# A change to a kernel

A Trainium2 kernel in raw Bass. Each change is traced through the code before it is run; then its result is given, and at the end why.

## The inputs

From the reference program:

~~~python
kernel_name = 'mk_conv_attn_hybrid_d4_conv_nchw256_r2_570b21'
~~~

The reference program's inputs, by name, type and shape:

~~~text
x: float32 [4, 128, 32, 32]
L0_conv_Wq: float32 [128, 128]
L0_conv_Wk: float32 [128, 128]
L0_conv_Wv: float32 [128, 128]
L0_conv_bq: float32 [128]
L0_conv_bk: float32 [128]
L0_conv_bv: float32 [128]
L1_conv_dw_w: float32 [3, 128, 1, 3, 3]
L1_conv_dw_b: float32 [3, 128]
L1_conv_pw_w: float32 [3, 384, 128]
L1_conv_pw_b: float32 [3, 384]
L1_conv_pos_w: float32 [3, 128, 1, 3, 3]
L1_conv_pos_b: float32 [3, 128]
L1_conv_fusion_w: float32 [128, 384]
L1_conv_fusion_b: float32 [128]
L2_attn_WQ: float32 [128, 128]
L2_attn_WK: float32 [128, 128]
L2_attn_WV: float32 [128, 128]
L2_ffn_gate_w: float32 [128, 16]
L2_ffn_gate_b: float32 [16]
L2_ffn_w1: float32 [16, 128, 256]
L2_ffn_w2: float32 [16, 128, 256]
L2_ffn_w3: float32 [16, 256, 128]
L3_attn_edge_index: int32 [2, 32768]
L3_attn_edge_attr: float32 [32768, 3]
L3_attn_Wq: float32 [128, 128]
L3_attn_bq: float32 [128]
L3_attn_Wk: float32 [128, 128]
L3_attn_bk: float32 [128]
L3_attn_Wv: float32 [128, 128]
L3_attn_bv: float32 [128]
L3_attn_Wo: float32 [128, 128]
L3_attn_bo: float32 [128]
L3_attn_We: float32 [3, 8]
L3_attn_be: float32 [8]
L3_ffn_router_w: float32 [8, 128]
L3_ffn_w1: float32 [8, 128, 128]
L3_ffn_b1: float32 [8, 128]
L3_ffn_w2: float32 [8, 128, 128]
L3_ffn_b2: float32 [8, 128]
~~~

## The kernel

This version passes the check below. Parts that the changes do not touch are left out, as marked.

~~~python
import struct
from contextlib import ExitStack
import concourse.bass as bass
from concourse import mybir
F32 = mybir.dt.float32
BF16 = mybir.dt.bfloat16
U16 = mybir.dt.uint16
U32 = mybir.dt.uint32
I32 = mybir.dt.int32
ALU = mybir.AluOpType
ACT = mybir.ActivationFunctionType
AX = mybir.AxisListType
P = 128
B, C, H, W = 4, 128, 32, 32
N = H * W
TILES = B * N // P
HEADS, HD = 8, 16
SLOT = 32
Q_PART = (0, 0, 1, 1, 0, 2)
K_PART = (0, 1, 0, 1, 2, 0)
STACK = len(Q_PART) * HD
TWO_ONES = struct.unpack("<f", struct.pack("<I", 0x3F803F80))[0]
class Stage(ExitStack):
    def __init__(self, nc):
        super().__init__()
        self.nc, self.sems = nc, []
# ... lines 27 to 31 left out
        for sem in self.sems:
# ... lines 33 to 35 left out
class Chain:
    def __init__(self, eng, sem, base=0):
        self.eng, self.sem, self.base, self.n = eng, sem, base, 0
# ... lines 39 to 51 left out
class Machine:
    def __init__(self, nc, ctx, ins):
        self.nc, self.ctx, self.ins = nc, ctx, ins
        self.xc = self.sb("x_channels", [P, B, N], F32)
        self.tt = self.xc[:].rearrange("p b (t c) -> p (b t) c", c=C)
        self.xnT = self.sb("normalised_channels", [P, B, N], F32)
        self.ident = self.sb("ident", [P, P], F32)
        self.identb = self.sb("identb", [P, P], BF16)
        self.sums_out, self.sums_in, self.inverse_out, self.inverse_in, self.gathered = (
            nc.alloc_semaphore(x) for x in ("sums_out", "sums_in", "inverse_out", "inverse_in", "gathered"))
        self.rounds = 0
        self.scattered, self.fetched = nc.alloc_semaphore("scattered"), [nc.alloc_semaphore(f"fetched{i}") for i in range(8)]
    def sb(self, name, shape, dt, ctx=None):
        return (ctx or self.ctx).enter_context(self.nc.sbuf_tensor(name, shape, dt))
    def psum(self, name, shape, ctx):
        return ctx.enter_context(self.nc.psum_tensor(f"{name}_bank", shape, F32))
    def sem(self, name, ctx):
        return ctx.semaphore(name)
# ... lines 70 to 87 left out
def group_norm(m, name, out_of, eps=1e-5):
    nc = m.nc
    with Stage(nc) as ctx:
        sb = lambda n, s, dt=F32: m.sb(f"{name}_{n}", s, dt, ctx)
        group, stats, mv, moments = sb("group", [P, P]), sb("stats", [P, B * 2, 6]), sb("mv", [P, B, 2]), sb("moments", [P, 2, B])
        gm, rstd, tmp, epsb = sb("gm", [P, 2, B]), sb("rstd", [P, B]), sb("tmp", [P, B]), sb("eps", [P, 1])
        ps = m.psum(f"{name}_ps", [P, 2 * B], ctx)
# ... lines 95 to 109 left out
        def _(dve):
# ... lines 111 to 128 left out
            for b in range(B):
                src, dst = out_of(b)
                last = dve.tensor_scalar(dst, src, gm[:, 0, b:b + 1], rstd[:, b:b + 1], ALU.subtract, ALU.mult)
            step(last)
def token_norm(m, name, keep=None, collected=None, eps=1e-5):
    nc = m.nc
    G = 4
    GROUPS = TILES // G
    with Stage(nc) as ctx:
        sb = lambda n, s, dt=F32: m.sb(f"{name}_{n}", s, dt, ctx)
# ... lines 139 to 142 left out
        ps = [m.psum(f"{name}_ps{i}", [P, G * P], ctx) for i in range(2)]
# ... lines 144 to 204 left out
def one_head_attention(m, name, wq, wk, wv, bq, bk, bv, scale, causal, routed=None):
    nc = m.nc
    T = N // P
    with Stage(nc) as ctx:
        sb = lambda n, s, dt=F32: m.sb(f"{name}_{n}", s, dt, ctx)
# ... lines 210 to 212 left out
        neg, rows, inv = sb("neg", [P, T]), sb("rows", [P, T]), sb("inv", [P, T])
        prob, probT = [sb(f"prob{i}", [P, N]) for i in range(2)], [sb(f"probT{i}", [P, T, P]) for i in range(2)]
# ... lines 215 to 217 left out
        t_ps = m.psum(f"{name}_t", [P, T, P], ctx)
        o_ps = m.psum(f"{name}_o", [P, 512], ctx)
# ... lines 220 to 222 left out
        S = {x: m.sem(f"{name}_{x}", ctx) for x in names}
        zeros = sb("zeros", [P, STEP_TILES * C]) if routed else None
        zeroed, cleared = m.sem(f"{name}_zeroed", ctx), m.sem(f"{name}_cleared", ctx)
# ... lines 226 to 249 left out
        def _(pe):
# ... lines 251 to 266 left out
            def attend(b, further):
                pe.wait_ge(S["qk_kept"], 2 * b + 2)
                def scores(t):
# ... lines 270 to 292 left out
                for t in range(T):
                    pe.wait_ge(S["masked" if causal else "exped"], b * T + t + 1)
# ... lines 295 to 317 left out
        def _(act):
            act.wait_ge(S["loaded"], 16 * (4 if causal else 6))
            def scale_out(b, t):
# ... lines 321 to 324 left out
                act.activation(out[t % 2][:], o_ps[:, 0:C], ACT.Copy, scale=inv[:, t:t + 1]).then_inc(S["scaled"], 1)
            def keep_turned(b, t):
# ... lines 327 to 329 left out
                act.activation(probT[t % 2][:, 0:width(t) // P, :], t_ps[:, 0:width(t) // P, :], ACT.Copy).then_inc(S["turn_kept"], 1)
            def keep_projection(b, i):
                to = (q, k)[i]
                act.wait_ge(S["qk_made"], 2 * b + 1 + i)
                if causal:
                    act.activation(to[:], s_ps[i][:], ACT.Copy).then_inc(S["qk_kept"], 1)
                else:
                    act.activation(to[:], s_ps[i][:], ACT.Identity, bias=bqk[:, i:i + 1]).then_inc(S["qk_kept"], 1)
            def attend(b, further):
                def exponentials(t):
# ... lines 340 to 342 left out
                    if causal:
                        act.activation(prob[t % 2][:, 0:width(t)], s_ps[t % 2][:, 0:width(t)], ACT.Exp, bias=neg[:, t:t + 1], scale=scale).then_inc(S["exped"], 1)
                    else:
                        act.activation(prob[t % 2][:], s_ps[t % 2][:], ACT.Exp, bias=neg[:, t:t + 1], accum_out=rows[:, t:t + 1]).then_inc(S["exped"], 1)
# ... lines 347 to 363 left out
        def _(dve):
# ... lines 365 to 370 left out
            with dve.Fori(0, B) as b:
                step = Chain(dve, S["dve"], b * PER)
                dve.wait_ge(S["v_made"], b + 1)
                if causal:
                    dve.tensor_copy(v[:], t_ps[:]).then_inc(S["v_kept"], 1)
                else:
                    dve.tensor_tensor(v[:], t_ps[:], bvb[:].rearrange("p (o c) -> p o c", o=1).broadcast_to((P, T, C)), ALU.add).then_inc(S["v_kept"], 1)
                def maximum(t):
                    dve.wait_ge(S["scored"], b * T + t + 1)
                    if causal:
                        step(dve.tensor_reduce(neg[:, t:t + 1], s_ps[t % 2][:], AX.X, ALU.max))
                        dve.tensor_scalar(neg[:, t:t + 1], neg[:, t:t + 1], -scale, None, ALU.mult).then_inc(S["maxed"], 1)
                    else:
                        dve.tensor_reduce(neg[:, t:t + 1], s_ps[t % 2][:], AX.X, ALU.max, negate=True).then_inc(S["maxed"], 1)
# ... lines 385 to 389 left out
                def mask(t):
                    dve.wait_ge(S["exped"], b * T + t + 1)
                    pr, n = prob[t % 2], width(t)
                    step(dve.tensor_tensor(pr[:, n - P:n], pr[:, n - P:n], tril[:], ALU.mult))
                    dve.scalar_tensor_tensor(out=pr[:, 0:n], in0=s_ps[t % 2][:, 0:n], scalar=0.0, in1=pr[:, 0:n], op0=ALU.not_equal,
                                             op1=ALU.mult, accum_out=rows[:, t:t + 1]).then_inc(S["masked"], 1)
                def invert(t):
# ... lines 397 to 400 left out
                    else:
                        dve.reciprocal(inv[:, t:t + 1], rows[:, t:t + 1]).then_inc(S["inverted"], 1)
# ... lines 403 to 406 left out
                for t in range(T):
                    if causal and t + 1 < T:
                        mask(t + 1)
                    if not causal:
# ... lines 411 to 413 left out
                        dve.tensor_copy(probT[t % 2][:], t_ps[:]).then_inc(S["turn_kept"], 1)
# ... lines 415 to 424 left out
                assert step.n == PER, step.n
def turn_activations(m, name, out=None):
    nc = m.nc
    G = 4
    with Stage(nc) as ctx:
        ps = [m.psum(f"{name}_ps{i}", [P, G * P], ctx) for i in range(4)]
# ... lines 431 to 433 left out
        GROUPS = TILES // G
        @block.tensor
        def _(pe):
            for g in range(GROUPS):
                if g >= 4:
                    pe.wait_ge(taken, g - 3)
                for t in range(G):
                    last = pe.transpose(ps[g % 4][:, t * P:(t + 1) * P], m.tt[:, g * G + t, :], m.ident[:])
                last.then_inc(turned, 1)
        @block.vector
        def _(dve):
            for g in range(GROUPS):
                dve.wait_ge(turned, g + 1)
                dve.tensor_copy(flat_x[:, g * G * P:(g + 1) * G * P], ps[g % 4][:]).then_inc(taken, 1)
        if out is not None:
# ... lines 449 to 454 left out
class HeadScratch:
    def __init__(self, nc, name, n):
        self.together = n <= 256
        shape = [3, P, B, n] if self.together else [B, 3, P, n]
        self.q, self.k = (nc.dram_tensor(f"{name}_{x}_parts", shape, BF16, kind="Internal").ap() for x in "qk")
# ... lines 460 to 471 stand in the diff
    KB = STACK + (3 if bias_parts is not None else 0)
    KM = KB + 3
    whole = scratch.together
    NBUF = B if whole else 1
    LB = min(B, 512 // n) if whole else 1
# ... lines 477 to 493 stand in the diff
            wide = [sb("wide", [P, 2 * n])]
        else:
            spread, inverse, wide = sb("spread", [P, SUMS]), sb("inverse", [P, SUMS]), [sb(f"wide{i}", [P, n]) for i in range(2)]
            sums_dram = nc.dram_tensor(f"{name}_sums_d", [4, n], F32, kind="Internal").ap()
            inverse_dram = nc.dram_tensor(f"{name}_inverse_d", [4, n], F32, kind="Internal").ap()
# ... lines 499 to 507 stand in the diff
        held, held_pe, held_dve, norm_step = (m.sem(f"{name}_{x}", ctx) for x in ("held", "held_pe", "held_dve", "norm"))
        inverted, divided = m.sem(f"{name}_inverted", ctx), m.sem(f"{name}_divided", ctx)
        sums_out, sums_in, inverse_out, inverse_in, rounds = m.sums_out, m.sums_in, m.inverse_out, m.inverse_in, m.rounds
        zeroed, ahead_loaded = m.sem(f"{name}_zeroed", ctx), m.sem(f"{name}_ahead_loaded", ctx)
        if not whole:
            m.rounds += 2 * B - 1
        block = ctx.enter_context(nc.Block())
        def query(b, rows, s, h, j, start, size):
            off = (((s * NH + h) * 4 + j) * NBUF + (b if whole else 0)) * CH + start
            return qs[rows, off:off + size]
        def key(b, rows, s, j, start, size):
            off = ((4 * s + j) * NBUF + (b if whole else 0)) * n + start
            return ks[rows, off:off + size]
        def behind(b, k, lag):
            back, place = divmod(k - lag, SLOTS)
            if isinstance(b, int) and not 0 <= b + back < B:
                return None, place
            return b + back, place
        def over(b):
            return isinstance(b, int) and b == B
        def first_use(b):
            return (0, 0) if isinstance(b, int) and b == 0 else (b * NUSES - 1, 1)
        def over_batches(eng, emit):
            emit(0, SLOTS)
            if whole:
                for b in range(1, B):
                    emit(b, SLOTS)
            else:
# ... lines 536 to 545 stand in the diff
            def load_qk(b, s, loaded):
# ... lines 547 to 568 stand in the diff
                for part in range(3):
                    if whole:
                        to = qs[KB + part:KB + part + 1, :].rearrange("o (g n) -> o g n", g=8)[:, 4 * c:4 * c + 4, b * n:(b + 1) * n]
                        for t in range(TQ):
                            sp.dma_start(to[:, :, t * TN:(t + 1) * TN], mrows[r][t:UC:TQ, part, :]).then_inc(row_loaded[r], 16)
                    else:
# ... lines 575 to 583 stand in the diff
                        rows(b, c)
            else:
                for s in range(2):
                    load_qk(0, s, qk_loaded[s])
                    if s == 0:
                        sp.wait_ge(cleared, 2)
                        if bias_parts is not None:
                            sp.dma_start(ks[STACK:KB, :], bias_parts.rearrange("l h n -> l (h n)")).then_inc(biased, 16)
                    load_v(0, s)
                for g in range(2 * B):
                    b, s = g // 2, g % 2
                    rows(b, s * NH)
                    if 1 <= g < 2 * B - 1:
                        sp.wait_ge(scored, 4 * g * NH * T)
                        load_qk((g + 1) // 2, (g + 1) % 2, qk_loaded[(g + 1) % 2])
                    for h in range(1, NH):
                        rows(b, s * NH + h)
# ... lines 601 to 606 stand in the diff
        def _(pe):
            if bias_parts is not None:
                pe.wait_ge(biased, 16)
            def wait(sem, value):
                if isinstance(value, int) and value <= 0:
                    return
                if TN < P:
                    hold(pe, sem, value, held_pe)
                else:
                    pe.wait_ge(sem, value)
            def emit(b, slots):
                done = first_use(b)
                uses = [0]
                def bank():
# ... lines 621 to 636 stand in the diff
                    ps = bank()[:].bitcast(BF16)
# ... lines 638 to 651 stand in the diff
                    if place % (NH * T) == 0:
# ... lines 653 to 685 stand in the diff
            if not whole:
                def divide_half(b, s):
                    done = 2 * b + s + 1
                    half = out[:, s, bass.ds(b, 1), :].rearrange("p o n -> p (o n)")
                    hold(pool, kept, b * CPB + (s + 1) * NH, held)
                    pool.dma_start(sums_dram, out[HD:P:SLOT, s, bass.ds(b, 1), :].rearrange("p o n -> p (o n)")).then_inc(sums_out, 16)
# ... lines 692 to 696 left out
                    pool.dma_start(wide[s][:], inverse_dram.rearrange("h (o n) -> h o n", o=1).broadcast_to((4, SLOT, n))).then_inc(inverse_in, 16)
# ... lines 698 to 705 left out
        def _(act):
            def emit(b, slots):
                for k in range(slots):
                    of, place = behind(b, k, LAG)
                    if of is None:
                        continue
# ... lines 712 to 721 stand in the diff
            def emit(b, slots):
                step = Chain(dve, dve_step, b * CPB * 3)
                done = first_use(b)
                uses = [0]
                def bank():
                    dve.wait_ge(first_made, done[0] + uses[0] + 1)
# ... lines 728 to 734 stand in the diff
                    dve.wait_ge(rows_ready, b * CPB + c + 1)
                def keep_rows(of, c):
                    ps = bank()[:].bitcast(BF16)
                    dve.tensor_copy(mrows[(of * CPB + c if whole else c) % NROW][:].rearrange("a b c -> a (b c)"), ps[0:UC, 0:3 * TN]).then_inc(first_used, 1)
                    dve.wait_ge(first_used, done[0] + uses[0])
                    dve.sem_inc(rows_made, 1)
                def keep_output(of, c):
                    s, h = c // NH, c % NH
                    dve.wait_ge(mixed, of * SLOTS + (c + 1) * T)
                    to = out[:, s, bass.ds(of, 1), h * CH:(h + 1) * CH].rearrange("p o n -> p (o n)")
                    dve.tensor_copy(to, o_ps[:, 0:CH]).then_inc(kept, 1)
                def divide(of):
                    hold(dve, kept, (of + 1) * CPB, held_dve)
# ... lines 748 to 750 left out
                    for s in range(2):
                        last = dve.stream_shuffle(sums[:, s], batch[:, s], [HD + r % HD for r in range(SLOT)])
# ... lines 753 to 758 left out
                def divide_chunk(of, c):
                    s, h = c // NH, c % NH
                    hold(dve, kept, of * CPB + c + 1, held_dve)
                    part, sums = out[:, s, of, h * CH:(h + 1) * CH], wide[1][:, 0:CH]
                    normed = Chain(dve, norm_step, 3 * h)
                    normed(dve.stream_shuffle(sums, part, [HD + r % HD for r in range(SLOT)]))
                    normed(dve.reciprocal(sums, sums))
                    normed(dve.tensor_tensor(part, part, sums, ALU.mult))
                def invert(of, s):
                    dve.wait_ge(sums_in, (rounds + 2 * of + s + 1) * 16)
# ... lines 769 to 775 stand in the diff
                        keep_rows(turned, place // T)
                    if not over(b) and k % T == T - 1:
                        rows_of(k // T)
                    of, place = behind(b, k, LAG + 1)
                    if of is not None and place % T == T - 1:
                        keep_output(of, place // T)
                        if whole and place == SLOTS - 1:
                            divide(of)
                        if not whole and over(b) and place // T >= NH:
                            divide_chunk(of, place // T)
                    if not whole:
                        of, place = behind(b, k, LAG + 4)
                        last_half = over(b) and place == SLOTS - 1
                        if of is not None and place % (NH * T) == NH * T - 1 and not last_half:
                            invert(of, place // (NH * T))
            over_batches(dve, emit)
def head_inputs(m, name, n, scratch, wq, wk, wv, bq, bk, bv, k_scale=1.0, padded=None, taps=None):
    nc = m.nc
    TN, size = min(P, n), int(n ** 0.5)
    together = scratch.together
    rounds = 1 if together else B
    one, room = n, n
# ... lines 798 to 800 left out
    CH = min(512, n)
    T, NC = n // TN, n // CH
    with Stage(nc) as ctx:
        sb = lambda nm, s, dt=F32: m.sb(f"{name}_{nm}", s, dt, ctx)
        src, pos, shared, sums = (sb(x, [P, n // one * room]) if taps is not None or x == "src" else None for x in ("src", "pos", "shared", "tap_sums"))
        wqk, wvp, bqk, bvp = sb("wqk", [P, 2, C]), sb("wvp", [P, 8, SLOT]), sb("bqk", [P, 2]), sb("bvp", [P, 8, SLOT])
        v = sb("values", [TN, 2, T * HEADS * SLOT])
        SHARED = 5
        OWN = 9 - SHARED
        product = [sb(f"product{i}", [P, n // one * room]) if taps is not None else None for i in range(2)]
        tapped, pos_made, shared_added, pos_added = (m.sem(f"{name}_{z}", ctx) for z in ("tapped", "pos_made", "shared_added", "pos_added"))
        x, rest, parts = [sb(f"x{i}", [P, n]) for i in range(2)], [sb(f"rest{i}", [P, n]) for i in range(2)], [sb(f"parts{i}", [P, 2, 3 * n], BF16) for i in range(2)]
# ... lines 813 to 820 left out
        def _(sp):
# ... lines 822 to 826 left out
            sp.dma_start(wvp[:, :, 0:HD], wv.rearrange("c (h d) -> c h d", d=HD)).then_inc(loaded, 16)
            sp.dma_start(bvp[:, :, 0:HD], bv.rearrange("(o h d) -> o h d", o=1, d=HD).broadcast_to((P, HEADS, HD))).then_inc(loaded, 16)
            for b in range(rounds):
                sp.wait_ge(stored, b * 48 + 96)
                for i, dram in enumerate((scratch.q, scratch.k)):
                    sp.wait_ge(split, 2 * b + i + 1)
                    sp.dma_start(scratch.batch(dram, b).rearrange("l p n -> p l n"), parts[i][:, b % 2, :].rearrange("p (l n) -> p l n", l=3)).then_inc(stored, 16)
                sp.wait_ge(taken, b + 2)
                to, values = (scratch.v.rearrange("b p t c -> p b (t c)"), v[:, 0, :].rearrange("p (b c) -> p b c", b=B)) if together else (
                    scratch.v[b], v[:, b % 2, :].rearrange("p (t c) -> p t c", t=T))
                sp.dma_start(to, values).then_inc(stored, 16)
            sp.wait_ge(stored, (rounds + 2) * 48)
        def part(b, i, level):
            return parts[i][:, bass.ds(b % 2, 1), level * n:(level + 1) * n].rearrange("p o n -> p (o n)")
        def window(b, i):
            if together:
                rows = B * (size + 2) - 2
# ... lines 844 to 868 left out
        def _(act):
            def place(b):
                for i in range(SHARED):
                    if i == 0:
                        act.activation(image(shared), window(b, 0), ACT.Identity, bias=taps[:, 1, 9:10], scale=taps[:, 1, 0:1]).then_inc(pos_made, 1)
                    else:
                        if i >= 3:
                            act.wait_ge(shared_added, (SHARED - 1) * b + i - 2)
                        act.activation(image(product[i % 2]), window(b, i), ACT.Copy, scale=taps[:, 1, i:i + 1]).then_inc(pos_made, 1)
            def cast_batch(b, further):
# ... lines 879 to 882 left out
                for i in range(2):
                    act.wait_ge(qk_kept, 2 * b + 3 + i)
                    act.activation(part(b, i, 0), x[i][:], ACT.Copy).then_inc(cast, 1)
                if taps is None and further:
                    act.wait_ge(v_made, b + 1)
                    act.activation(src[:], at(m.xnT, b + 1), ACT.Copy).then_inc(staged, 1)
                for i in range(2):
                    act.wait_ge(left, 2 * b + i + 1)
                    act.activation(part(b, i, 1), rest[i][:], ACT.Copy).then_inc(cast, 1)
# ... lines 892 to 894 left out
            else:
                act.activation(src[:], m.xnT[:, 0, :], ACT.Copy).then_inc(staged, 1)
            over_batches(act, cast_batch)
        @block.tensor
        def _(pe):
# ... lines 900 to 904 left out
            with pe.Fori(0, rounds) as b:
                pe.wait_ge(staged, b + 1)
                pe.wait_ge(qk_kept, 2 * b + 2)
                for i in range(2):
                    for c in range(NC):
                        pe.matmul(qk_ps[i][:, c * CH:(c + 1) * CH], wqk[:, i, :], chunk(c), start=True, stop=True).then_inc(qk_made, 1)
# ... lines 911 to 915 left out
        def _(dve):
            dve.sem_inc(taken, 1)
            dve.sem_inc(stored, 96)
            def convolve(b, i):
# ... lines 920 to 922 left out
                else:
                    dve.wait_ge(tapped, b * 8 + i)
                    dve.scalar_tensor_tensor(out=image(sums if i < 8 else src), in0=window(b, i), scalar=weight, in1=image(sums), op0=ALU.mult, op1=ALU.add).then_inc(tapped if i < 8 else staged, 1)
            def split_batch(b, further):
# ... lines 927 to 954 left out
                to = v[:, bass.ds(b % 2, 1), :].rearrange("p o (t c) -> p (o t) c", t=T)
# ... lines 956 to 968 left out
class Picks:
    def __init__(self, m, ctx, name, n_experts):
        self.one_hot = [m.sb(f"{name}_pick{i}", [P, TILES, n_experts], F32, ctx) for i in range(2)]
        self.weight = m.sb(f"{name}_weight", [P, TILES, 2], F32, ctx)
        self.slots = [m.sb(f"{name}_slots{i}", [P, TILES], U32, ctx) for i in range(2)]
def route(m, name, n_experts, gate, gate_bias, picks, combine=None, combineT=None):
    nc = m.nc
    E = n_experts
    with Stage(nc) as ctx:
        sb = lambda nm, s, dt=F32: m.sb(f"{name}_{nm}", s, dt, ctx)
# ... lines 979 to 981 left out
        ps = m.psum(f"{name}_ps", [P, TILES, E], ctx)
        dT_ps = [m.psum(f"{name}_d{i}", [P, 512], ctx) for i in range(2)] if combineT is not None else None
        loaded, made, counted, compared, exped, combined, turned, taken, dve_step = (
# ... lines 985 to 1046 left out
ROUTED_TILES = 2 * TILES + 16
STEP_TILES = 40
class Routed:
    def __init__(self, m, ctx):
        rows = (ROUTED_TILES + STEP_TILES) * P
        self.x = m.nc.dram_tensor("routed_x", [rows, C], F32, kind="Internal").ap()
        self.y = m.nc.dram_tensor("routed_y", [ROUTED_TILES * P, C], F32, kind="Internal").ap()
        self.tile_expert = m.sb("tile_expert", [1, ROUTED_TILES], I32, ctx)
def clear_routed(sp, pool, routed, zeros, zeroed, cleared):
    if pool is not None:
        pool.memset(zeros[:], 0.0).then_inc(zeroed, 1)
    if sp is not None:
        sp.wait_ge(zeroed, 1)
        rows = routed.x.rearrange("(k p r) c -> k p (r c)", p=P, r=STEP_TILES)
# ... lines 1061 to 1063 left out
def edge_bias(m, name, ctx, targets, attributes, we, be, bias_parts):
    nc = m.nc
    EDGES = targets.shape[0]
    CHUNK, KEYS = 8192, N // P
    CHUNKS = EDGES // CHUNK
    sb = lambda nm, s, dt=F32: m.sb(f"{name}_{nm}", s, dt, ctx)
# ... lines 1070 to 1072 left out
    place, miss, best, found, index = sb("place", [P, CHUNKS, KEYS]), sb("miss", [P, CHUNKS, KEYS]), sb("best", [P, KEYS]), sb("found", [P, KEYS]), sb("index", [P, KEYS], U32)
    rows, rowsT, wb = sb("rows", [P, KEYS, 4]), sb("rowsT", [4, N]), sb("wb", [4, HEADS])
    bias, rest, parts = sb("bias", [HEADS, N]), sb("rest", [HEADS, N]), sb("parts", [HEADS, 3, N], BF16)
    ps, b_ps = m.psum(f"{name}_ps", [P, N], ctx), m.psum(f"{name}_b", [P, N], ctx)
    dram = nc.dram_tensor(f"{name}_targets", [EDGES], U16, kind="Internal").ap()
# ... lines 1078 to 1149 left out
class ExpertWeights:
    def __init__(self, m, ctx, n_experts, hidden, w1, w2, w3):
        self.hidden, self.chunks = hidden, hidden // P
        self.w12, self.w3 = m.sb("expert_w12", [P, n_experts, 2 * hidden], F32, ctx), m.sb("expert_w3", [P, n_experts, self.chunks, C], F32, ctx)
        self.dram = w1, w2, w3
    def load(self, sp, loaded):
        w1, w2, w3 = self.dram
        sp.dma_start(self.w12[:, :, 0:self.hidden], w1.rearrange("e c h -> c e h")).then_inc(loaded, 16)
        sp.dma_start(self.w12[:, :, self.hidden:], w2.rearrange("e c h -> c e h")).then_inc(loaded, 16)
        sp.dma_start(self.w3[:], w3.rearrange("e (k h) c -> h e k c", k=self.chunks)).then_inc(loaded, 16)
def dispatch_tokens(m, name, picks, routed, xn, weights, beside):
    nc = m.nc
    E = picks.one_hot[0].shape[2]
    with Stage(nc) as ctx:
        beside_sync, beside_prepare, beside_gpsimd, beside_vector, beside_tensor = beside(ctx)
        weights_loaded = m.sem(f"{name}_weights_loaded", ctx)
        sb = lambda nm, s, dt=F32: m.sb(f"{name}_{nm}", s, dt, ctx)
        before, ones = sb("before", [P, P]), sb("ones", [P, P])
        both, total, scan = sb("both", [P, TILES, E]), sb("total", [P, TILES, E]), [sb(f"scan{i}", [P, TILES, E]) for i in range(2)]
# ... lines 1169 to 1202 left out
        def _(dve):
# ... lines 1204 to 1216 left out
            base, slot = scan[now], scan[1 - now]
# ... lines 1218 to 1244 left out
def routed_experts(m, name, n_experts, weights, routed):
# ... lines 1246 to 1249 left out
    with Stage(nc) as ctx:
        sb = lambda nm, s, dt=F32: m.sb(f"{name}_{nm}", s, dt, ctx)
# ... lines 1252 to 1254 left out
        x_ps, h_ps, t_ps, y_ps = ([m.psum(f"{name}_{x}{i}", [P, 512], ctx) for i in range(2)] for x in ("xp", "hp", "tp", "yp"))
# ... lines 1256 to 1358 left out
def gelu_experts(m, name, n_experts, w1, b1, w2, b2, combine, combineT, xn):
    nc = m.nc
    E, TG = n_experts, 4
    GROUPS = TILES // TG
    with Stage(nc) as ctx:
        sb = lambda nm, s, dt=F32: m.sb(f"{name}_{nm}", s, dt, ctx)
# ... lines 1365 to 1367 left out
        o_ps = [m.psum(f"{name}_o{i}", [P, 512], ctx) for i in range(2)]
        b_ps = m.psum(f"{name}_b", [P, 512], ctx)
        loaded, staged, opened, made, mixed, biased, bias_added, added = (
# ... lines 1371 to 1411 left out
        def _(dve):
# ... lines 1413 to 1416 left out
            def add_group(g, further):
                group = m.tt[:, bass.ds(g * TG, TG), :]
# ... lines 1419 to 1437 left out
class Ahead:
    def __init__(self, plain, padded):
        self.plain, self.padded = plain, padded
        self.loads = len(plain) + 8 * len(padded)
    def clear(self, pool, zeroed):
        for to, _ in self.padded:
            pool.memset(to[:], 0.0).then_inc(zeroed, 1)
    def load(self, sp, zeroed, loaded):
        for to, dram in self.plain:
            sp.dma_start(to, dram).then_inc(loaded, 16)
        sp.wait_ge(zeroed, len(self.padded))
        for to, rows in self.padded:
            for half in range(2):
                for j in range(4):
                    first = half * 64 + j * HD
                    sp.dma_start(to[j * SLOT:j * SLOT + HD, half, :], rows[first:first + HD, :]).then_inc(loaded, 16)
        sp.wait_ge(loaded, self.loads * 16)
def output_projection(m, name, heads_out, wp, bob):
    nc = m.nc
    T = N // P
    with Stage(nc) as ctx:
        sb = lambda nm, s, dt=F32: m.sb(f"{name}_{nm}", s, dt, ctx)
        src, total = [sb(f"src{i}", [P, 2, N]) for i in range(2)], [sb(f"total{i}", [P, T, C]) for i in range(2)]
        ps = [m.psum(f"{name}_ps{i}", [P, T, C], ctx) for i in range(2)]
# ... lines 1462 to 1464 left out
        def _(act):
            act.sem_inc(made, 2)
            with act.Fori(0, B // 2) as i:
                for p in range(2):
                    b = 2 * i + p
                    act.wait_ge(made, b + 1)
                    act.activation(src[p][:], heads_out[:, :, bass.ds(b, 1), :].rearrange("p h o n -> p (h o) n"), ACT.Copy).then_inc(staged, 1)
# ... lines 1472 to 1483 left out
        def _(dve):
            dve.sem_inc(taken, 2)
            dve.sem_inc(added, 2)
            with dve.Fori(0, B // 2) as i:
                for p in range(2):
# ... lines 1489 to 1491 left out
                    dve.tensor_tensor(total[p][:], ps[p][:], bob[:].rearrange("p (o c) -> p o c", o=1).broadcast_to((P, T, C)), ALU.add).then_inc(taken, 1)
# ... lines 1493 to 1516 left out
def fuse_scales(m, name, outs, wp, up2, up4, fb):
    nc = m.nc
    with Stage(nc) as ctx:
        sb = lambda nm, s, dt=F32: m.sb(f"{name}_{nm}", s, dt, ctx)
        s2, s4, f = sb("s2", [P, 2, 256]), sb("s4", [P, 2, 64]), sb("f", [P, 3, C])
        f_ps, ps = m.psum(f"{name}_f", [P, 4, C], ctx), m.psum(f"{name}_ps", [P, N], ctx)
# ... lines 1523 to 1525 left out
        def _(pe):
            with pe.Fori(0, B) as b:
# ... lines 1528 to 1535 left out
                for c in range(2):
                    for half in range(2):
                        pe.matmul(ps[:, c * 512:(c + 1) * 512], wp[0][:, half, :], outs[0][:, half, bass.ds(b, 1), c * 512:(c + 1) * 512].rearrange("p o n -> p (o n)"), start=(half == 0), stop=False)
                pe.wait_ge(kept, 2 * b + 2)
                for c in range(2):
                    to, cols = ps[:, c * 512:(c + 1) * 512], slice(c * 512, (c + 1) * 512)
                    for k in range(2):
                        pe.matmul(to, f[:, k, :], up2[:, k, cols], start=False, stop=False)
                    last = pe.matmul(to, f[0:64, 2, :], up4[:, cols], start=False, stop=True)
                last.then_inc(fused, 1)
        @block.vector
        def _(dve):
            dve.sem_inc(added, 1)
            def fuse_batch(b, further):
# ... lines 1550 to 1556 left out
                dve.scalar_tensor_tensor(out=batch, in0=ps[:], scalar=fb[:, 0:1], in1=batch, op0=ALU.add, op1=ALU.add).then_inc(added, 1)
            def stage_coarse(b):
                for to, src in ((s2, outs[1]), (s4, outs[2])):
                    dve.tensor_copy(to[:], src[:, :, bass.ds(b, 1), :].rearrange("p h o n -> p (h o) n")).then_inc(staged, 1)
# ... lines 1561 to 1564 left out
def scaled_attention_block(m, ins):
    nc = m.nc
    sizes = (H, H // 2, H // 4)
    with ExitStack() as outer:
        outs = [m.sb(f"scale{i}_out", [P, 2, B, s * s], F32, outer) for i, s in enumerate(sizes)]
        scratch = [HeadScratch(nc, f"scale{i}", s * s) for i, s in enumerate(sizes)]
        with Stage(nc) as ctx:
            padded = [m.sb(f"padded{i}", [P, B, s + 2, s + 2], F32, ctx) for i, s in enumerate(sizes)]
# ... lines 1573 to 1575 left out
            with nc.Block() as block:
                @block.sync
                def _(sp):
                    for i in range(3):
                        for j, kind in enumerate(("dw", "pos")):
# ... lines 1581 to 1587 left out
            inside = lambda b: padded[0][:, b, 1:H + 1, 1:W + 1]
            group_norm(m, "gn1", lambda b: (m.xc[:, b, :].rearrange("p (y x) -> p y x", x=W), inside(b)))
            pool_by_two(m, "pool2", padded[0], H, padded[1])
            pool_by_two(m, "pool4", padded[1], H // 2, padded[2])
            for i, s in enumerate(sizes):
# ... lines 1593 to 1598 stand in the diff
                up2, up4, fb = m.sb("up2", [P, 2, N], F32, outer), m.sb("up4", [64, N], F32, outer), m.sb("fb", [P, 1], F32, outer)
                fusion_w = ins["L1_conv_fusion_w"]
# ... lines 1601 to 1607 stand in the diff
        m = Machine(nc, ctx, ins)
        make_identities(m)
        group_norm(m, "gn0", lambda b: (m.xc[:, b, :], m.xnT[:, b, :]))
        one_head_attention(m, "attn0", *(ins[f"L0_conv_{x}"] for x in ("Wq", "Wk", "Wv", "bq", "bk", "bv")), 1.0, False)
        scaled_attention_block(m, ins)
        turn_activations(m, "to_tokens")
        token_norm(m, "ln2")
        with ExitStack() as layer:
# ... lines 1616 to 1619 left out
            bias_parts = nc.dram_tensor("bias_parts", [3, HEADS, N], BF16, kind="Internal").ap()
            beside = lambda ctx: edge_bias(m, "edges", ctx, ins["targets"], ins["attributes"], ins["L3_attn_We"], ins["L3_attn_be"], bias_parts)
# ... lines 1622 to 1628 left out
        with ExitStack() as layer:
            heads_out = m.sb("heads_out", [P, 2, B, N], F32, layer)
            scratch = HeadScratch(nc, "edge", N)
            head_inputs(m, "in3", N, scratch, *(ins[f"L3_attn_{x}"] for x in ("Wq", "Wk", "Wv", "bq", "bk", "bv")), k_scale=HD ** -0.5)
            wo, bo = m.sb("wo", [P, 2, C], F32, layer), m.sb("bo", [P, C], F32, layer)
            ahead = Ahead([(bo[:], ins["L3_attn_bo"].rearrange("(o c) -> o c", o=1).broadcast_to((P, C)))], [(wo, ins["L3_attn_Wo"])])
            many_heads_attention(m, "heads3", N, scratch, heads_out, 1.0, bias_parts, ahead)
# ... lines 1636 to 1643 left out
def spreading_matrix(factor):
    import numpy as np
    def line(fine):
        at_ = (np.arange(fine) + 0.5) / factor - 0.5
        weight = np.maximum(0.0, 1.0 - np.abs(at_[None, :] - np.arange(fine // factor)[:, None]))
        return weight / weight.sum(0, keepdims=True)
    return np.kron(line(H), line(W)).astype(np.float32)
def kernel(**inputs):
# ... lines 1652 to 1666 left out
    for name in arrays:
        arrays[name] = np.ascontiguousarray(arrays[name])
        ins[name] = nc.dram_tensor(name, arrays[name].shape, mybir.dt.from_np(arrays[name].dtype), kind="ExternalInput").ap()
# ... lines 1670 to 1672 left out
~~~

## The check

Each version is built for the chip and then run in the instruction-level simulator with its race detector on. The run must end, and the outputs must be finite and agree with the reference within bounds. A version can fail by a data race, a semaphore race, a deadlock, NaN or inf, wrong values, a read of memory that it has not written, or a refusal by the build. The simulator fills memory that was never written with NaN and refuses most reads of bytes that still belong to an earlier tile.

## Change 1, to the kernel above

~~~diff
--- before.py
+++ after.py
@@ -460,12 +460,32 @@
         self.v = nc.dram_tensor(f"{name}_v", [B, min(P, n), n // min(P, n), HEADS * SLOT], F32, kind="Internal").ap()
     def batch(self, dram, b):
         return dram.rearrange("l c b n -> l c (b n)") if self.together else dram[b]
+class HeadsEarly:
+    def __init__(self, m, ctx, name, n, scratch):
+        self.n, self.scratch, self.LB = n, scratch, min(B, 512 // n)
+        self.qs, self.ks = (m.sb(f"{name}_{x}", [P, 8 * B * n], BF16, ctx) for x in ("qs", "ks"))
+        self.vs = m.sb(f"{name}_vs", [min(P, n), B, n // min(P, n), 8 * SLOT], F32, ctx)
+        self.cleared = m.nc.alloc_semaphore(f"{name}_cleared")
+        self.qk_loaded = [m.nc.alloc_semaphore(f"{name}_qk_loaded{i}") for i in range(B // self.LB)]
+        self.v_loaded = [m.nc.alloc_semaphore(f"{name}_v_loaded{i}") for i in range(B // self.LB)]
+    def load(self, sp):
+        n, LB = self.n, self.LB
+        for i in range(B // LB):
+            part = slice(i * LB * n, (i + 1) * LB * n)
+            for parts, dram, slots in ((self.qs, self.scratch.q, Q_PART), (self.ks, self.scratch.k, K_PART)):
+                for slot, level in enumerate(slots):
+                    to = parts[slot * HD:(slot + 1) * HD, :].rearrange("r (g n) -> r g n", g=8)[:, :, part]
+                    sp.dma_start(to, dram[level].rearrange("(g r) b n -> r g (b n)", r=HD)[:, :, part]).then_inc(self.qk_loaded[i], 16)
+            sp.dma_start(self.vs[:, i * LB:(i + 1) * LB], self.scratch.v[i * LB:(i + 1) * LB].rearrange("b p t c -> p b t c")).then_inc(self.v_loaded[i], 16)
+    def clear(self, pool):
+        for rows in (self.qs, self.ks):
+            pool.memset(rows[STACK:STACK + 3, :].bitcast(F32), TWO_ONES).then_inc(self.cleared, 1)
 def split_in_three(eng, step, parts, x, rest):
     step(eng.tensor_copy(parts[:, 0], x))
     step(eng.tensor_tensor(rest, x, parts[:, 0], ALU.subtract))
     step(eng.tensor_copy(parts[:, 1], rest))
     return eng.tensor_tensor(parts[:, 2], rest, parts[:, 1], ALU.subtract)
-def many_heads_attention(m, name, n, scratch, out, scale, bias_parts=None, ahead=None):
+def many_heads_attention(m, name, n, scratch, out, scale, bias_parts=None, ahead=None, early=None, later=()):
     nc = m.nc
     TN, CH = min(P, n), min(512, n)
     T, NH, NC = n // TN, n // CH, n // CH
@@ -477,17 +497,26 @@
     CPB, TQ = 2 * NH, CH // TN
     UC = 4 * TQ
     R, SLOTS = UC // T, CPB * T
+    G = R if whole else 1
+    HP = min(4, 512 // CH) if whole else 1
+    GR = 4 // HP
     LAG = T + (6 if whole else 2)
-    NUSES = CPB * (UC + 1)
+    NUSES = CPB * (UC // G + 1)
     LOADS = 2 * len(Q_PART) * 16
-    assert NUSES % 2 == 0 and SLOTS * 4 % 8 == 0
+    assert NUSES % 2 == 0 and SLOTS % 2 == 0
     NROW = B * CPB if whole else CPB
     SUMS = 4 * n // P
     with Stage(nc) as ctx:
         sb = lambda nm, s, dt=F32: m.sb(f"{name}_{nm}", s, dt, ctx)
-        qs, ks = (sb(x, [P, 8 * NBUF * n], BF16) for x in ("qs", "ks"))
-        vs = sb("vs", [TN, B if whole else 1, T, 8 * SLOT])
-        prob = [sb(f"prob{i}", [TN, CH]) for i in range(8)]
+        if early is not None:
+            qs, ks, vs, cleared, qk_loaded, v_loaded = early.qs, early.ks, early.vs, early.cleared, early.qk_loaded, early.v_loaded
+        else:
+            qs, ks = (sb(x, [P, 8 * NBUF * n], BF16) for x in ("qs", "ks"))
+            vs = sb("vs", [TN, 1, T, 8 * SLOT])
+            cleared = m.sem(f"{name}_cleared", ctx)
+            qk_loaded = [m.sem(f"{name}_qk_loaded{s}", ctx) for s in range(2)]
+            v_loaded = [m.sem(f"{name}_v_loaded{i}", ctx) for i in range(2)]
+        prob = [sb(f"prob{i}", [TN, HP * CH]) for i in range(2 * GR)]
         mx, mrest, mparts = sb("mx", [TN, UC]), sb("mrest", [TN, UC]), sb("mparts", [TN, 3, UC], BF16)
         mrows = [sb(f"mrows{c}", [UC, 3, TN], BF16) for c in range(NROW)]
         if whole:
@@ -499,9 +528,7 @@
         n_ps = [m.psum(f"{name}_n{i}", [P, 1024], ctx) for i in range(2)]
         t_ps = [m.psum(f"{name}_t{i}", [P, 512], ctx) for i in range(3)]
         o_ps = m.psum(f"{name}_o", [P, 512], ctx)
-        cleared, biased = m.sem(f"{name}_cleared", ctx), m.sem(f"{name}_biased", ctx)
-        qk_loaded = [m.sem(f"{name}_qk_loaded{s}", ctx) for s in range(B // LB if whole else 2)]
-        v_loaded = [m.sem(f"{name}_v_loaded{i}", ctx) for i in range(B // LB if whole else 2)]
+        biased = m.sem(f"{name}_biased", ctx)
         row_loaded = [m.sem(f"{name}_row_loaded{c}", ctx) for c in range(NROW)]
         first_made, first_used, rows_ready, rows_made = (m.sem(f"{name}_{x}", ctx) for x in ("first_made", "first_used", "rows_ready", "rows_made"))
         scored, exped, mixed, kept, dve_step = (m.sem(f"{name}_{x}", ctx) for x in ("scored", "exped", "mixed", "kept", "dve"))
@@ -536,10 +563,10 @@
                 with eng.Fori(1, B) as b:
                     emit(b, SLOTS)
             emit(B, LAG + (1 if whole else 4))
-        def score_bank(b, place, j):
+        def score_bank(b, place, g):
             if whole:
-                return (4 * (b * SLOTS + place) + j) % 3, 3
-            q, per = 4 * place + j, 4 * SLOTS
+                return (GR * (b * SLOTS + place) + g) % 3, 3
+            q, per = GR * place + g, GR * SLOTS
             return q % 3, (3 if q >= 3 else per + q - max(x for x in range(per) if x % 3 == q % 3))
         @block.sync
         def _(sp):
@@ -547,22 +574,15 @@
                 for parts, dram, slots in ((qs, scratch.q, Q_PART), (ks, scratch.k, K_PART)):
                     for slot, level in enumerate(slots):
                         rows = slice(slot * HD, (slot + 1) * HD)
-                        if whole:
-                            to = parts[rows, :].rearrange("r (g n) -> r g n", g=8)[:, :, b * n:(b + LB) * n]
-                            src = dram[level].rearrange("(g r) b n -> r g (b n)", r=HD)[:, :, b * n:(b + LB) * n]
+                        to, src = parts[rows, 4 * s * n:4 * (s + 1) * n], dram[b, level].rearrange("(g r) n -> r g n", r=HD)[:, 4 * s:4 * (s + 1), :]
+                        if parts is qs:
+                            to, src = to.rearrange("r (c j n) -> r c j n", c=NH, j=4), src.rearrange("r j (c n) -> r c j n", c=NH)
                         else:
-                            to, src = parts[rows, 4 * s * n:4 * (s + 1) * n], dram[b, level].rearrange("(g r) n -> r g n", r=HD)[:, 4 * s:4 * (s + 1), :]
-                            if parts is qs:
-                                to, src = to.rearrange("r (c j n) -> r c j n", c=NH, j=4), src.rearrange("r j (c n) -> r c j n", c=NH)
-                            else:
-                                to = to.rearrange("r (j n) -> r j n", j=4)
+                            to = to.rearrange("r (j n) -> r j n", j=4)
                         sp.dma_start(to, src).then_inc(loaded, 16)
             def load_v(b, s):
-                if whole:
-                    sp.dma_start(vs[:, b:b + LB], scratch.v[b:b + LB].rearrange("b p t c -> p b t c")).then_inc(v_loaded[b // LB], 16)
-                else:
-                    cols = slice(s * 4 * SLOT, (s + 1) * 4 * SLOT)
-                    sp.dma_start(vs[:, 0, :, cols], scratch.v[b, :, :, cols]).then_inc(v_loaded[s], 16)
+                cols = slice(s * 4 * SLOT, (s + 1) * 4 * SLOT)
+                sp.dma_start(vs[:, 0, :, cols], scratch.v[b, :, :, cols]).then_inc(v_loaded[s], 16)
             def rows(b, c):
                 sp.wait_ge(rows_made, b * CPB + c + 1)
                 r = (b * CPB + c) % NROW
@@ -575,9 +595,6 @@
                         sp.dma_start(qs[KB + part:KB + part + 1, c * 4 * CH:(c + 1) * 4 * CH].rearrange("o (u q) -> o u q", q=TN),
                                      mrows[r][:, part, :]).then_inc(row_loaded[r], 16)
             if whole:
-                for b in range(0, B, LB):
-                    load_qk(b, None, qk_loaded[b // LB])
-                    load_v(b, None)
                 sp.wait_ge(cleared, 2)
                 for b in range(B):
                     for c in range(CPB):
@@ -601,6 +618,8 @@
                     if 1 <= g < 2 * B - 1:
                         sp.wait_ge(kept, g * NH)
                         load_v((g + 1) // 2, (g + 1) % 2)
+                    if 1 <= g <= len(later):
+                        later[g - 1].load(sp)
             if ahead is not None:
                 ahead.load(sp, zeroed, ahead_loaded)
         @block.tensor
@@ -621,16 +640,19 @@
                     wait(first_used, done[0] + uses[0] - 1)
                     uses[0] += 1
                     return n_ps[(done[1] + uses[0] - 1) % 2]
-                def first_pass(u):
-                    c, j, t = u // UC, u % UC // TQ, u % TQ
-                    s, h = c // NH, c % NH
+                def first_pass(units):
+                    u = units[0]
                     if whole and u == 0:
                         wait(qk_loaded[b // LB], LOADS)
                     elif not whole and u % (NH * UC) == 0:
-                        wait(qk_loaded[s], (b + 1) * LOADS)
+                        wait(qk_loaded[u // (NH * UC)], (b + 1) * LOADS)
                     ps = bank()
-                    for i in range(NC):
-                        last = pe.matmul(ps[0:TN, i * CH:(i + 1) * CH], query(b, slice(0, KB), s, h, j, t * TN, TN), key(b, slice(0, KB), s, j, i * CH, CH), start=True, stop=True)
+                    for place, u in enumerate(units):
+                        c, j, t = u // UC, u % UC // TQ, u % TQ
+                        s, h = c // NH, c % NH
+                        for i in range(NC):
+                            at_ = place * n + i * CH
+                            last = pe.matmul(ps[0:TN, at_:at_ + CH], query(b, slice(0, KB), s, h, j, t * TN, TN), key(b, slice(0, KB), s, j, i * CH, CH), start=True, stop=True)
                     last.then_inc(first_made, 1)
                 def turn_maxima(of, c):
                     wait(rows_ready, of * CPB + c + 1)
@@ -638,14 +660,17 @@
                     for part in range(3):
                         last = pe.transpose(ps[0:UC, part * TN:(part + 1) * TN], mparts[:, part, :], m.identb[0:TN, 0:TN])
                     last.then_inc(first_made, 1)
-                def second_pass(of, place, heads):
+                def second_pass(of, place, groups):
                     c, t = place // T, place % T
-                    if t == 0 and 0 in heads:
+                    if t == 0 and 0 in groups:
                         wait(row_loaded[of * CPB + c if whole else c], 48 * TQ if whole else (of + 1) * 48)
-                    for j in heads:
-                        i, back = score_bank(of, place, j)
-                        wait(exped, 4 * (of * SLOTS + place) + j + 1 - back)
-                        pe.matmul(t_ps[i][0:TN, 0:CH], key(of, slice(0, KM), c // NH, j, t * TN, TN), query(of, slice(0, KM), c // NH, c % NH, j, 0, CH), start=True, stop=True).then_inc(scored, 1)
+                    for g in groups:
+                        i, back = score_bank(of, place, g)
+                        wait(exped, GR * (of * SLOTS + place) + g + 1 - back)
+                        for j in range(g * HP, (g + 1) * HP):
+                            first = (j % HP) * CH
+                            last = pe.matmul(t_ps[i][0:TN, first:first + CH], key(of, slice(0, KM), c // NH, j, t * TN, TN), query(of, slice(0, KM), c // NH, c % NH, j, 0, CH), start=True, stop=True)
+                        last.then_inc(scored, 1)
                 def mix(of, place):
                     c, t = place // T, place % T
                     s = c // NH
@@ -653,33 +678,38 @@
                         wait(v_loaded[of // LB if whole else s], 16 if whole else (of + 1) * 16)
                     if t == 0:
                         wait(kept, of * CPB + c)
-                    wait(exped, 4 * (of * SLOTS + place + 1))
+                    wait(exped, GR * (of * SLOTS + place + 1))
                     for j in range(4):
-                        i = (4 * (of * SLOTS if whole else 0) + 4 * place + j) % 8
-                        last = pe.matmul(o_ps[SLOT * j:SLOT * (j + 1), 0:CH], vs[:, of if whole else 0, t, (4 * s + j) * SLOT:(4 * s + j + 1) * SLOT], prob[i][:], start=(t == 0), stop=(t == T - 1))
+                        i = (GR * place + j // HP) % (2 * GR)
+                        first = (j % HP) * CH
+                        last = pe.matmul(o_ps[SLOT * j:SLOT * (j + 1), 0:CH], vs[:, of if whole else 0, t, (4 * s + j) * SLOT:(4 * s + j + 1) * SLOT], prob[i][:, first:first + CH], start=(t == 0), stop=(t == T - 1))
                     last.then_inc(mixed, 1)
                 for k in range(slots):
                     units = range(R * k, R * (k + 1)) if not over(b) else ()
                     of, place = behind(b, k, LAG)
-                    for u in units[:R // 2]:
-                        first_pass(u)
+                    for u in units[:R // 2:G]:
+                        first_pass(range(u, u + G))
                     if of is not None:
-                        second_pass(of, place, (0, 1))
-                    for u in units[R // 2:]:
-                        first_pass(u)
+                        second_pass(of, place, range(GR // 2))
+                    for u in units[R // 2::G] if G == 1 else ():
+                        first_pass(range(u, u + G))
                     turned, at_ = behind(b, k, 1)
                     if at_ % T == T - 1 and turned is not None:
                         turn_maxima(turned, at_ // T)
                     if of is not None:
-                        second_pass(of, place, (2, 3))
+                        second_pass(of, place, range(GR // 2, GR))
                     of, place = behind(b, k, LAG + 1)
                     if of is not None:
                         mix(of, place)
             over_batches(pe, emit)
         @block.gpsimd
         def _(pool):
-            for rows in (qs, ks):
-                pool.memset(rows[STACK:KM, :].bitcast(F32), TWO_ONES).then_inc(cleared, 1)
+            if early is None:
+                for rows in (qs, ks):
+                    pool.memset(rows[STACK:KM, :].bitcast(F32), TWO_ONES).then_inc(cleared, 1)
+            for one in later:
+                one.clear(pool)
+                pool.wait_ge(one.cleared, 2)
             if ahead is not None:
                 pool.wait_ge(cleared, 2)
                 ahead.clear(pool, zeroed)
@@ -712,10 +742,10 @@
                     group = of * SLOTS + place
                     if not isinstance(group, int) or group >= 2:
                         act.wait_ge(mixed, group - 1)
-                    for j in range(4):
-                        act.wait_ge(scored, 4 * group + j + 1)
-                        to = prob[(4 * (group if whole else place) + j) % 8]
-                        act.activation(to[:], t_ps[score_bank(of, place, j)[0]][0:TN, 0:CH], ACT.Exp, scale=scale).then_inc(exped, 1)
+                    for g in range(GR):
+                        act.wait_ge(scored, GR * group + g + 1)
+                        to = prob[(GR * place + g) % (2 * GR)]
+                        act.activation(to[:], t_ps[score_bank(of, place, g)[0]][0:TN, 0:HP * CH], ACT.Exp, scale=scale).then_inc(exped, 1)
             over_batches(act, emit)
         @block.vector
         def _(dve):
@@ -728,7 +758,8 @@
                     uses[0] += 1
                     return n_ps[(done[1] + uses[0] - 1) % 2]
                 def maximum(u):
-                    dve.tensor_reduce(mx[:, u % UC:u % UC + 1], bank()[0:TN, 0:n], AX.X, ALU.max, negate=True).then_inc(first_used, 1)
+                    scores = bank()[0:TN, 0:G * n].rearrange("p (g n) -> p g n", g=G)
+                    dve.tensor_reduce(mx[:, u % UC:u % UC + G], scores, AX.X, ALU.max, negate=True).then_inc(first_used, 1)
                 def rows_of(c):
                     dve.wait_ge(first_used, done[0] + uses[0])
                     split_in_three(dve, step, mparts[:], mx[:], mrest[:]).then_inc(rows_ready, 1)
@@ -769,7 +800,7 @@
                     dve.reciprocal(inverse[:], spread[:]).then_inc(inverted, 1)
                 for k in range(slots):
                     if not over(b):
-                        for u in range(R * k, R * (k + 1)):
+                        for u in range(R * k, R * (k + 1), G):
                             maximum(u)
                     turned, place = behind(b, k, 1)
                     if place % T == T - 1 and turned is not None:
@@ -1593,6 +1624,7 @@
                 pw, pb = ins["L1_conv_pw_w"], ins["L1_conv_pw_b"]
                 head_inputs(m, f"in{i}", s * s, scratch[i], *(pw[i, :, j * C:(j + 1) * C] for j in range(3)),
                             *(pb[i, j * C:(j + 1) * C] for j in range(3)), padded=padded[i], taps=taps[i])
+        early = [None] + [HeadsEarly(m, outer, f"scale{i}", sizes[i] ** 2, scratch[i]) for i in (1, 2)]
         for i, s in enumerate(sizes):
             if i == 2:
                 wp = [m.sb(f"fuse_w{i}", [P, 2, C], F32, outer) for i in range(3)]
@@ -1601,7 +1633,8 @@
                 ahead = Ahead([(up2[:], ins["c_up2"].rearrange("(k p) n -> p k n", p=P)), (up4[:], ins["c_up4"]),
                                (fb[:], ins["L1_conv_fusion_b"].rearrange("(c o) -> c o", o=1))],
                               [(wp[j], fusion_w[j * C:(j + 1) * C, :]) for j in range(3)])
-            many_heads_attention(m, f"heads{i}", s * s, scratch[i], outs[i], HD ** -0.5, ahead=ahead if i == 2 else None)
+            many_heads_attention(m, f"heads{i}", s * s, scratch[i], outs[i], HD ** -0.5, ahead=ahead if i == 2 else None,
+                                 early=early[i], later=early[1:] if i == 0 else ())
         fuse_scales(m, "fuse", outs, wp, up2, up4, fb)
 def hybrid_kernel(nc, ins, out):
     with ExitStack() as ctx:
~~~

### Trace

1. The hunks, in order.
- Class `HeadsEarly`: SBUF `qs`, `ks`, `vs` for one small scale, semaphores `cleared`, `qk_loaded`, `v_loaded`, and methods `load` and `clear`.
- Signature: `early`, `later`.
- Constants: `G`, `HP`, `GR`, a new `NUSES`, a new assert. Buffers come from `early` or the stage; `prob` becomes 2*GR tiles of HP*CH columns.
- Semaphores: only `biased` stays in its old place.
- `score_bank`: counts groups instead of heads.
- Sync: the whole-case loads go, and `later[g - 1].load(sp)` is added.
- PE: `first_pass` takes several units per use of `n_ps`; `second_pass` puts HP heads in one `t_ps` bank; `mix` re-indexes `prob`.
- Pool: memsets skipped with `early`; `later` ones cleared.
- ACT: one Exp per group. DVE: one reduce per G units.
- Caller: builds `early`, passes both arguments.

2. Constants by hand.
- n=1024: CH=512, T=8, NH=2, CPB=4, UC=16, R=2, SLOTS=32, not whole; G=1, HP=1, GR=4, NUSES=68.
- n=256: CH=256, T=2, NH=1, CPB=2, TQ=2, UC=8, R=4, SLOTS=4; G=4, HP=2, GR=2, NUSES=6, LAG=8, LB=2.
- n=64: TN=CH=64, T=1, UC=4, R=4, SLOTS=2; G=4, HP=4, GR=1, NUSES=4, LAG=7, LB=4.

The assert holds for all three.

3. Does `NUSES` still match the bank uses? At n=256, batch 0 makes four first passes. The turn `behind(b, k, 1)` with odd place fires at k=2 only; place 3 turns in batch 1 at k=0. That is 5 = NUSES-1, and `first_use(b)` gives `b * NUSES - 1` with parity 1, so batch 1 starts on bank 1 after five uses. At n=64, batch 0 makes two first passes and one turn, 3 = NUSES-1. The last `emit(B, …)` makes one turn. DVE calls `bank()` once per `maximum` and once per `keep_rows`, in the order maxima then turn; PE does first pass then turn. The counts agree.

4. Does slicing cover every unit? With R=4, G=4, `units[:R // 2:G]` is range(4k, 4k+2, 4), the single value 4k, and `first_pass(range(u, u + G))` takes 4k to 4k+3. The second loop is `()` unless G == 1. At n=1024, `units[:1:1]` and `units[1::1]` give the old halves. On an empty tuple the slice is empty, so `units[0]` is not reached. Four units never cross a chunk, since UC is 8 or 4.

5. First-pass columns: `at_ = place * n + i * CH`. At n=256 these are 0, 256, 512, 768, each 256 wide, so none crosses the 512-column bank edge; at n=64 they end at 256. Each matmul is `start=True, stop=True`. Could a later start harm the neighbour in its bank? The Trainium skill's PSUM page says the first flag clears bits over the bank, not data. Nothing accumulates here, so the values stay. `last.then_inc(first_made, 1)` sits on the final matmul, and the TensorE page states that matmuls complete in order.

6. DVE reduce: the input is `[TN, G, n]` and the output is `mx[:, u % UC:u % UC + G]`. At n=256, k=1, u=4 gives columns 4 to 7, matching units 4 to 7. `rows_of(k // T)` comes at k=1 and waits `first_used` for `done[0] + uses[0]`, now fewer but still every use. The next reduce into `mx` follows the split, whose reads of `mx` are chained by `step`. At T=1, `keep_rows` of the previous chunk precedes `rows_of` in the slot, so PE's transposes of `mparts` have ended before it is rewritten.

7. Second pass and `t_ps`. At n=256, group q writes columns 0 and 256 of bank q % 3; `back`=3, so q=3 waits `exped` ≥ 1, which is the Exp of q=0 on that bank. ACT reads `0:HP * CH`, 512 or 256 columns, all written before `scored`. At GR=1 the first call has `range(0)` and does nothing; the second has (0), so the `row_loaded` wait with `0 in groups` still runs once. At n=1024 the old non-whole formula stands with GR=4.

8. `prob` reuse. ACT writes `(GR * place + g) % (2 * GR)`, and PE reads `(GR * place + j // HP) % (2 * GR)` at column `(j % HP) * CH`. Does dropping the batch term shift the parity? GR*SLOTS is 8 (mod 4 is 0) and 2 (mod 2 is 0), so no. A tile returns after two groups, and `act.wait_ge(mixed, group - 1)` says group-2 is mixed. Mix waits `GR * (of * SLOTS + place + 1)`, exactly the Exp count after that group.

9. Can these waits cycle? At GR=2, the second pass of group g needs `exped` up to 2g-1, that is group g-1's first Exp, which needs `mixed` ≥ g-2. PE mixed group g-2 in the slot before (LAG+1), giving g-1. At GR=1 the demand is group g-3. No cycle.

10. Early loads. `HeadsEarly.load` issues 12 DMAs of 16 per `qk_loaded[i]`, 192 = `LOADS`; PE waits this at u==0 with `b // LB`. List lengths are 2 and 1 in both places. `v_loaded[i]` gets 16, waited in `mix` under `place % (NH * T) == 0`. Do the scratch tensors hold data? All three `head_inputs` calls precede `early`, and each ends in `sp.wait_ge(stored, (rounds + 2) * 48)`. `load` runs at g=1 and g=2 of the eight rounds, so both scales are fetched. It does not wait for landing; buffers live in `outer`, and the consumers wait for the full count.

11. Clear. `clear` fills partitions 96 to 98, since without bias KM = 99 and KB = 96; the loads fill 0 to 95, so DMA and memset never meet. Two increments per `cleared`. In the small scale, `sp.wait_ge(cleared, 2)` precedes the row DMAs over `qs`, and the second pass reads `ks` rows 96 to 98 behind `row_loaded`. First passes read only `slice(0, KB)`. Scale 2's `pool.wait_ge(cleared, 2)` is already met. The semaphores are not in a `Stage`, so its exit over `self.sems` does not touch them; that loop's body is left out.

12. Space at scale 0, in KiB: machine 32.75, `outs` 42, early 40 + 12 = 52, `qs`/`ks` 32, `vs` 8, `prob` 16, `mrows` 3, `wide` 8, plus under one for the rest: about 194 to 195. The SBUF page gives ≈208 usable, so over 10 remain. `up2`, `up4` and `wp` come after this stage frees. PSUM stays 4+3+1 banks. Names such as `scale1_qs` meet no other.

13. Removed lines: the whole-case `load_qk`/`load_v` are replaced by step 10, and the sole remaining callers are non-whole, where `vs[:, 0, …]` fits the shape with 1. The `hold` body is left out; its callers pass the same kind of sem and value.

14. Weighing. No printed line leads to a fault. The riskiest new access is PE reading `early.qs` filled by DMAs issued in an earlier block; `wait(qk_loaded[b // LB], LOADS)` closes it. What remains open is the unseen Stage exit and the space total. The forecast is a pass.

Verdict before the run: it passes the check (chance of passing: 88 in 100).

### Result

The version passed the check. It also gave the right result on a Trainium2 chip.

## Why change 1 passed

A near version failed with a data race:

~~~text
RaceCondition: Serialization hazard (Pool instruction with Q7 core 0 writing SBUF partitions 96-111 then Pool instruction with Q7 core 6 writing SBUF partitions 96-111): the earlier instruction is Pool instruction #53 and engine Pool is only synchronized with Pool instructions through #49 when the current instruction issues; two Q7 cores both reading, or both writing, the same 16 SBUF partitions at the same time can corrupt data and hang the Pool engine (seen on trn2 hardware). Make the Pool engine wait for the earlier instruction's completion before it issues the current one.
Earlier instruction:
[cut]
~~~

From that version to this one:

~~~diff
--- before.py
+++ after.py
@@ -710,4 +710,5 @@
             for one in later:
                 one.clear(pool)
+                pool.wait_ge(one.cleared, 2)
             if ahead is not None:
                 pool.wait_ge(cleared, 2)
~~~

The weak spot is Pool following Pool. `pool.memset(rows[STACK:STACK + 3, :]...)` starts at partition 96, so its core 0 writes the 96-111 slice. A later Pool compute instruction starting at partition 0 writes that slice with core 6.

The rule comes from the message: two cores must not write the same 16 partitions at once, so Pool must await the earlier instruction's completion. The Trainium skill's GPSIMD page agrees that consecutive Pool instructions are no barrier between cores.

Scale 0's own two memsets were protected before the change and still are: `sp.wait_ge(cleared, 2)` precedes row loads, which lead through `scored`, `exped`, `mixed` and `kept` to `hold(pool, kept, ...)`. In the near version, nothing in the printed lines of scale 0's compute waits on the new `one.cleared`.

The near version differs only by lacking `pool.wait_ge(one.cleared, 2)`. Its message has Pool synchronized through #49 and a conflict with #53. The gap of four fits the two `later` objects times two memsets. The later instruction is likely Pool arithmetic on `half` in the left-out lines after `divide_half`; the message as printed does not name it. With the wait, both memsets of each object complete before Pool goes on.

The trace in hindsight. The forecast was right. The trace nevertheless passed over the deciding place: step 11 counted "Two increments per `cleared`" and checked DMA against memset, but never set the new memsets beside later Pool instructions, so the added wait's purpose went unstated. Step 14 ranked PE's read of `early.qs` as riskiest; the near run points to Pool instead.

Recounts hold: bank uses of 5 and 3 in batch 0, `LOADS` of 192, and about 193.75 KiB before small tiles. Step 11's remark on the Stage exit and step 13's on `hold` rested on left-out bodies. The pass settles, for this build and run, the space total and the Stage exit doubt.

To carry over. When a change adds Pool memsets starting at a nonzero partition, check whether Pool itself, directly or through a chain of semaphores, awaits their completion before a later Pool instruction reaches those partitions with a different Q7 core.
